# A change to a kernel

A Trainium2 kernel in raw Bass. Each change is traced through the code before it is run; then its result is given, and at the end why.

## The inputs

From the reference program:

~~~python
kernel_name = 'mk_adj_preln_d4_adj_128_f2ca2a'
~~~

The reference program's inputs, by name, type and shape:

~~~text
x: float32 [64, 256, 128]
adj: float32 [64, 256, 256]
L0_gnn_W: float32 [128, 128]
L0_gnn_b: float32 [128]
L1_gnn_att_w: float32 [256]
L1_gnn_att_b: float32 []
L2_gnn_W1: float32 [256, 128]
L2_gnn_b1: float32 [128]
L2_gnn_g1: float32 [128]
L2_gnn_be1: float32 [128]
L2_gnn_W2: float32 [256, 128]
L2_gnn_b2: float32 [128]
L2_gnn_g2: float32 [128]
L2_gnn_be2: float32 [128]
L3_gnn_ws0: float32 [128, 128]
L3_gnn_bs0: float32 [128]
L3_gnn_wd0: float32 [128, 128]
L3_gnn_bd0: float32 [128]
L3_gnn_wn0: float32 [128, 128]
L3_gnn_bn0: float32 [128]
L3_gnn_wu0: float32 [384, 128]
L3_gnn_bu0: float32 [128]
L3_gnn_ws1: float32 [128, 128]
L3_gnn_bs1: float32 [128]
L3_gnn_wd1: float32 [128, 128]
L3_gnn_bd1: float32 [128]
L3_gnn_wn1: float32 [128, 128]
L3_gnn_bn1: float32 [128]
L3_gnn_wu1: float32 [384, 128]
L3_gnn_bu1: float32 [128]
L3_gnn_ws2: float32 [256, 128]
L3_gnn_bs2: float32 [128]
L3_gnn_wd2: float32 [256, 128]
L3_gnn_bd2: float32 [128]
L3_gnn_wn2: float32 [256, 128]
L3_gnn_bn2: float32 [128]
L3_gnn_wu2: float32 [384, 128]
L3_gnn_bu2: float32 [128]
L3_gnn_ws3: float32 [384, 128]
L3_gnn_bs3: float32 [128]
L3_gnn_wd3: float32 [384, 128]
L3_gnn_bd3: float32 [128]
L3_gnn_wn3: float32 [384, 128]
L3_gnn_bn3: float32 [128]
L3_gnn_wu3: float32 [384, 128]
L3_gnn_bu3: float32 [128]
~~~

## The kernel

This version passes the check below. Parts that the changes do not touch are left out, as marked.

~~~python
from contextlib import ExitStack
import concourse.bass as bass
from concourse import mybir
P = 128
ALU = mybir.AluOpType
ACT = mybir.ActivationFunctionType
AX = mybir.AxisListType
F32 = mybir.dt.float32
BF16 = mybir.dt.bfloat16
I32 = mybir.dt.int32
U32 = mybir.dt.uint32
B, N, D = 64, 256, 128
NB = N // P
GB = 4
GROUPS = B // GB
# ... lines 16 to 158 left out
UNITS = GB * NB
HALF = UNITS // 2
BY_ACT = 6
LOWEST = -3.4028235e38
RING = 4
L3_SLOT = (0, 1, 2, 2, 2)
def of(b):
    return slice(b * NB, (b + 1) * NB)
# ... lines 167 to 180 left out
def network(nc, w, keep, out):
    with ExitStack() as stack:
# ... lines 183 to 186 left out
        adj_l0 = plan.sb("adj_l0", [P, UNITS, N])
        adjT = plan.sb("adjT", [P, GB, NB, N])
        adj_x = plan.sb("adj_x", [P, UNITS, N])
        adj_l3 = plan.sb("adj_l3", [P, GB, NB, N])
        cols = plan.sb("cols", [P, UNITS, 4, 32])
        sign_sums = plan.sb("sign_sums", [P, 2, B * NB])
        value = plan.sb("value", [P, UNITS, SLOTS])
        indexT = plan.sb("indexT", [P, CHUNKS, UNITS * P], BF16)
        parts = plan.sb("parts", [P, UNITS, 3, D], BF16)
        own = plan.sb("own", [P, UNITS, D])
        hT2 = plan.sb("hT2", [P, GB, N])
        h3 = plan.sb("h3", [P, GB, NB, D])
        W1c, b1c = keep["W1"], bc["L2_gnn_b1"]
# ... lines 200 to 204 left out
        signs = junk
# ... lines 206 to 212 left out
        aggT = plan.view("aggT", [P, GB, N], at)
# ... lines 214 to 241 left out
        degree_eps = plan.sb("degree_eps", [P, UNITS])
        norm = plan.sb("norm", [P, UNITS])
# ... lines 244 to 246 left out
        var = plan.sb("var", [P, UNITS])
        rstd = plan.sb("rstd", [P, UNITS])
# ... lines 249 to 258 left out
        needed_g = plan.sb("needed_g", [1, 1])
        n_slots = plan.sb("n_slots", [1, GROUPS], I32)
        top = plan.sb("top", [P, UNITS, 8])
# ... lines 262 to 266 left out
        nvar = plan.sb("nvar", [P, UNITS])
        nrstd = plan.sb("nrstd", [P, UNITS])
# ... lines 269 to 278 left out
        names = ("consts", "w1_ready",
                 "degree_ready", "eps_ready", "norm_ready", "var0_ready", "rstd0_ready", "hn_ready", "adj_turned",
                 "adjT_kept", "sum_made", "sum_kept", "out_made", "z0_low_ready", "exp_ready", "x0_ready", "var1_ready",
                 "rstd1_ready", "abs_step", "signed",
# ... lines 283 to 285 left out
                 "u_clipped", "artanh_ready", "sigmoid_ready", "gated", "c_ready", "s_made", "s_read", "norm2_ready",
# ... lines 287 to 293 stand in the diff
                 "mv3_ready", "var3_ready", "rstd3_ready", "h3_ready", "h3_turned", "h3_kept", "adj3_turned",
                 "adjT3_kept", "row_squared", "col_squared", "summed3", "clamped3", "inv_ready", "norms_spread",
                 "scaled3", "sd_made", "sd_kept", "f_made", "f_kept", "f_turned", "x_ready")
        sem = {n: s.sem(n) for n in names}
# ... lines 298 to 308 left out
        ps_agg = flat_agg.rearrange("p (b n) -> p b n", b=GB)
        ps_m = [t[:].rearrange("p c (u d) -> p (c u) d", d=D) for t in (bank_b, bank_c)]
# ... lines 311 to 314 left out
        ps_out = [bank_d[:, i, N:2 * N] for i in range(2)]
# ... lines 316 to 321 stand in the diff
        def _(sp):
            def load(dst, z, done):
                for b in range(GB):
                    sp.dma_start(dst(b), w["adj"][bass.ds(z * GB + b, 1)].rearrange(
                        "b (k p) j -> p (b k) j", p=P)).then_inc(done[b], 16)
            def load_l0(z):
                load(lambda b: adj_l0[:, of(b)], z, adj_in)
            def load_x(z):
                sp.wait_ge(sem["var0_ready"], z)
# ... lines 331 to 345 left out
                    sp.wait_ge(sem["signed"], (g + 3) * (2 * UNITS))
# ... lines 347 to 367 left out
            sp.wait_ge(sem["signed"], 2 * UNITS)
# ... lines 369 to 382 left out
        def _(pool):
# ... lines 384 to 395 left out
            minus_half = neg_half[:, 0:UNITS]
            count = pool.alloc_register("before_pool")
# ... lines 398 to 401 left out
            def layer0_powers(z_):
                pool.wait_ge(sem["var0_ready"], z_ + 1)
                nc.gpsimd.tensor_tensor(rstd[:], var[:], minus_half, ALU.pow).then_inc(sem["rstd0_ready"], 1)
                pool.wait_ge(sem["eps_ready"], z_ + 1)
                nc.gpsimd.tensor_tensor(norm[:], degree_eps[:], minus_half, ALU.pow).then_inc(sem["norm_ready"], 1)
            def layer1_rstd(z_):
                pool.wait_ge(sem["var1_ready"], z_ + 1)
                nc.gpsimd.tensor_tensor(rstd[:], var[:], minus_half, ALU.pow).then_inc(sem["rstd1_ready"], 1)
            def split_m(a):
                done = pool.snap(a * GB)
                pool.wait_ge(sem["nvar_ready"], a + 1)
# ... lines 413 to 432 stand in the diff
                    units = slice(half_ * HALF, (half_ + 1) * HALF)
                    pool.wait_ge(sem["z_made"], steps * 2 + (half_ + 1))
                    nc.gpsimd.tensor_tensor(z[par][:, units], z[par][:, units], wide(bc["L2_gnn_be1"])[:, units],
                                            ALU.add).then_inc(sem["z_ready"], 1)
# ... lines 437 to 442 left out
                def pool_step(par, step, slot, first=False):
                    for half_ in range(2):
                        units = slice(half_ * HALF, (half_ + 1) * HALF)
# ... lines 446 to 459 left out
                after = pool.snap(count)
                shift(1, after, 0)
                shift(1, after, 1)
                diagonals(1, after, pool.snap(pairs * 2 - 1))
            def mix(g, l1=True, l0=True, l3=True, u=True):
                a, z_, t = g + 1, g + 2, g - 1
                if l1:
                    done = pool.snap(a * GB)
# ... lines 468 to 485 stand in the diff
                        nc.gpsimd.tensor_tensor(gate[:, b], gate[:, b], adjT[:, b].rearrange("p k n -> p (k n)"),
                                                ALU.mult).then_inc(sem["gated"], 1)
                    for b in range(GB):
                        pool.wait_ge(sem["ln_ready"], done + (b + 1))
                        nc.gpsimd.tensor_tensor(total[:, b], pair[:, b, 0], pair[:, b, 1], ALU.add).then_inc(sem["total_ready"], 1)
                if u:
                    pool.wait_ge(sem["mv3_ready"], g + 1)
                    pool.sem_inc(keep["held"], 1)
                    nc.gpsimd.tensor_scalar(var3[:], mv3[:, :, 1], LN_EPS, 1.0, ALU.add, ALU.mult).then_inc(sem["var3_ready"], 1)
                    pool.wait_ge(sem["var3_ready"], g + 1)
                    nc.gpsimd.tensor_tensor(rstd3[:], var3[:], minus_half, ALU.pow).then_inc(sem["rstd3_ready"], 1)
                if l1:
                    pool.wait_ge(sem["norm2_ready"], a + 1)
                    nc.gpsimd.tensor_tensor(small["norm1"][:], small["norm2c"][:], half[:], ALU.pow).then_inc(sem["norm1_ready"], 1)
# ... lines 500 to 514 left out
            mix(GROUPS - 1, l1=False, l0=False)
            mix(GROUPS, l1=False, l0=False, u=False)
        @block.scalar
        def _(act):
            count = act.alloc_register("before_act")
# ... lines 520 to 535 stand in the diff
                    for k in range(NB):
                        u = b * NB + k
                        if u >= 2:
                            act.wait_ge(sem["abs_step"], z_ * UNITS + (u - 1))
                        nc.scalar.activation(junk[:, u % 2], adj_l0[:, u], ACT.Abs,
                                             accum_out=degree[:, u:u + 1]).then_inc(sem["abs_step"], 1)
                act.wait_ge(sem["abs_step"], z_ * UNITS + UNITS)
                act.sem_inc(sem["degree_ready"], 1)
# ... lines 544 to 547 left out
            def layer0_keep_sums(z_):
                for i in range(2):
                    act.wait_ge(sem["sum_made"], z_ * GB + (2 * i + 2))
                    nc.scalar.activation(sumT[:, 2 * i:2 * i + 2], bank_a[:, i].rearrange("p (b n) -> p b n", b=2),
                                         ACT.Copy).then_inc(sem["sum_kept"], 1)
# ... lines 553 to 556 left out
            def squares(t, b):
                act.wait_ge(adj3_in[b], t * 16 + 16)
                for k in range(NB):
                    act.wait_ge(sem["row_squared"], t * UNITS + (b * NB + k))
                    nc.scalar.activation(junk3[:, 0], adj_l3[:, b, k], ACT.Square,
                                         accum_out=sums[:, b, 0, k:k + 1]).then_inc(sem["row_squared"], 1)
                act.wait_ge(sem["adj3_turned"], t * GB + (b + 1))
                for k in range(NB):
                    act.wait_ge(sem["col_squared"], t * UNITS + (b * NB + k))
                    nc.scalar.activation(junk3[:, 1], ps_l3[b % 2][:, k], ACT.Square,
                                         accum_out=sums[:, b, 1, k:k + 1]).then_inc(sem["col_squared"], 1)
                nc.scalar.activation(adjT3[:, b], ps_l3[b % 2], ACT.Copy).then_inc(sem["adjT3_kept"], 1)
            def keep_sd(t, l, b):
                act.wait_ge(sem["sd_made"], t * (4 * GB) + (l * GB + b + 1))
                if l == 0:
                    act.wait_ge(x_stored[b], t * 16)
                nc.scalar.activation(sd[:, b], ps_l3[b % 2], ACT.Copy).then_inc(sem["sd_kept"], 1)
            def keep_f(t, l, b):
                act.wait_ge(sem["f_made"], t * (4 * GB) + (l * GB + b + 1))
                nc.scalar.activation(fT[:, b, L3_SLOT[l + 1]], ps_f[b % 2], ACT.Tanh,
                                     bias=keep["l3_c"][:, l:l + 1]).then_inc(sem["f_kept"], 1)
            def seed(par, half_):
                units = slice(half_ * HALF, (half_ + 1) * HALF)
                nc.scalar.activation(ps_m[par][:, units], own[:, units], ACT.Copy).then_inc(sem["seeded"], 1)
# ... lines 581 to 592 stand in the diff
                act.wait_ge(sem["onehot_ready"], first_ahead + 1)
# ... lines 594 to 611 stand in the diff
                    seed(par, 0)
# ... lines 613 to 619 stand in the diff
                    units = slice(half_ * HALF, (half_ + 1) * HALF)
                    act.wait_ge(sem["z_ready"], steps * 2 + (half_ + 1))
                    act.wait_ge(sem["summed"], steps * 2 + (half_ + 1))
                    nc.scalar.activation(msg[par][:, units], z[par][:, units], ACT.Gelu).then_inc(sem["msg_ready"], 1)
# ... lines 624 to 648 left out
                after = act.snap(count)
# ... lines 650 to 653 left out
                act.wait_ge(sem["onehot_ready"], after + (g * 2 + 2))
            def mix(g, l1=True, l0=True, l3=True, u=True):
                a, z_, t = g + 1, g + 2, g - 1
                def keep_rows(i):
                    act.wait_ge(sem["cols_turned"], a * 2 + (i + 1))
                    for q in range(4):
                        ins = nc.scalar.activation(rows[0:RANKS, 2 * i:2 * i + 2, q],
                                                   bank_a[32 * q:32 * q + RANKS, i].rearrange("p (b n) -> p b n", b=2), ACT.Copy)
                    ins.then_inc(sem["rows_kept"], 1)
# ... lines 663 to 711 stand in the diff
                    act.preload_act_table_set(LN_EXP_TABLES)
# ... lines 713 to 716 left out
                    if l0:
                        act.wait_ge(sem["gated"], a * GB + GB)
                for b in range(GB):
                    if l0:
# ... lines 721 to 738 stand in the diff
                        nc.scalar.activation(pair[:, b, 1], pair[:, b, 0], ACT.Ln, bias=1.0, scale=-1.0)
                        nc.scalar.activation(pair[:, b, 0], pair[:, b, 0], ACT.Ln, bias=1.0).then_inc(sem["artanh_ready"], 1)
                if l0:
                    layer0_exp(z_)
# ... lines 743 to 765 stand in the diff
# ... lines 766 to 769 left out
            with act.Fori(1, GROUPS - 2) as g:
# ... lines 771 to 778 left out
        def _(dve):
# ... lines 780 to 792 left out
            count = dve.alloc_register("before_dve")
# ... lines 794 to 813 left out
            def layer0_stats(z_):
                dve.wait_ge(x_in, z_ * 16 + 16)
                dve.sem_inc(keep["held"], 1)
# ... lines 817 to 825 stand in the diff
                    v.tensor_scalar(normed[:, u], xg[:, u], mv0[:, u, 0:1], rstd[:, u:u + 1], ALU.subtract, ALU.mult)
                dve.drain()
            def layer0_scaled(z_):
                dve.wait_ge(sem["norm_ready"], z_ + 1)
                for b in range(GB):
                    for u in range(b * NB, (b + 1) * NB):
                        ins = v.tensor_scalar(hn[:, u], normed[:, u], 0.0, norm[:, u:u + 1], ALU.max, ALU.mult)
                    ins.then_inc(sem["hn_ready"], 1)
            def layer0_z(z_):
# ... lines 835 to 845 left out
            def layer0_finish(z_):
                xg = nodes(z_)
                for b in range(GB):
                    dve.wait_ge(sem["exp_ready"], z_ * GB + (b + 1))
                    v.scalar_tensor_tensor(xg[:, of(b)], z0_low[:, of(b)], -1.0, normed[:, of(b)], ALU.add, ALU.add)\
                        .then_inc(sem["x0_ready"], 1)
                dve.wait_ge(sem["x0_ready"], z_ * GB + GB)
                dve.sem_inc(keep["held"], 1)
                layernorm_sums(xg, stats, mv)
                dve.drain()
                v.tensor_scalar(var[:], mv[:, :, 1], LN_EPS, None, ALU.add).then_inc(sem["var1_ready"], 1)
            def needed_slots(a):
                dve.wait_ge(sem["signed"], a * (2 * UNITS) + 2 * UNITS)
# ... lines 859 to 861 left out
                v.scalar_tensor_tensor(needed[:], negatives[:], float(N), sign_sums[:, 0, group], ALU.mult, ALU.add)
                dve.drain()
                v.tensor_reduce(needed_p[:], needed[:], AX.X, ALU.max).then_inc(sem["needed_ready"], 1)
            def keep_slots(a):
# ... lines 866 to 872 stand in the diff
                these = slice(part_ * HALF, (part_ + 1) * HALF)
# ... lines 874 to 881 stand in the diff
                    for u in units:
# ... lines 883 to 892 stand in the diff
                dve.drain()
                v.tensor_scalar(nvar[:], nmv[:, :, 1], LN_EPS, None, ALU.add).then_inc(sem["nvar_ready"], 1)
                dve.wait_ge(sem["nrstd_ready"], a + 1)
# ... lines 896 to 908 stand in the diff
                    for u in range(half_ * HALF, (half_ + 1) * HALF):
                        ins = v.scalar_tensor_tensor(z[par][:, u], ps_m[par][:, u], prstd[:, u:u + 1],
# ... lines 911 to 935 left out
                after = dve.snap(count)
# ... lines 937 to 941 left out
            def mix(g, l1=True, l0=True, l3=True, u=True):
# ... lines 943 to 992 left out
                                    ALU.add).then_inc(sem["upd_read"], 1)
# ... lines 994 to 996 left out
                    v.tensor_scalar(nvar[:], nmv[:, :, 1], LN_EPS, None, ALU.add).then_inc(sem["upd_var_ready"], 1)
                def update_normed():
                    dve.wait_ge(sem["upd_rstd_ready"], g + 1)
# ... lines 1000 to 1019 left out
                def clamp_norms(i):
                    dve.wait_ge(sem["col_squared"], t * UNITS + (i + 1) * (UNITS // 2))
                    v.tensor_scalar(clamped[:, 2 * i:2 * i + 2], sums[:, 2 * i:2 * i + 2], 1e-24, None,
                                    ALU.max).then_inc(sem["clamped3"], 1)
# ... lines 1024 to 1030 left out
                def clamp_pair(b):
                    dve.wait_ge(sem["pair_made"], a * GB + (b + 1))
                    v.tensor_scalar(pair[:, b, 0], bank_b[:, 0], -2.0, MIN_NORM, ALU.mult, ALU.max).then_inc(sem["square_ready"], 1)
                    dve.wait_ge(sem["square_ready"], a * GB + (b + 1))
                    v.tensor_tensor(pair[:, b, 1], pair[:, b, 0], bank_b[:, 1], ALU.add).then_inc(sem["pair_read"], 1)
                def clamp_den(b):
                    dve.wait_ge(sem["pair_read"], a * GB + (b + 1))
                    v.tensor_scalar(pair[:, b, 1], pair[:, b, 1], MIN_NORM, None, ALU.max).then_inc(sem["pair_clamped"], 1)
# ... lines 1039 to 1043 left out
                def clip():
                    for b in range(GB):
                        dve.wait_ge(sem["s_ready"], a * GB + (b + 1))
                        v.tensor_scalar(pair[:, b, 0], pair[:, b, 0], MAX_TANH, None, ALU.min).then_inc(sem["u_clipped"], 1)
# ... lines 1048 to 1126 left out
                def store_output(b):
                    dve.wait_ge(sem["f_turned"], t * GB + (b + 1))
                    first = dve.snap((t % RING) * GB + b)
                    v.tensor_tensor(xout[:, b, :, 0], ring[:, bass.ds(first, 1)].rearrange("p a k d -> p (a k) d"),
                                    ps_out[b % 2].rearrange("p (k d) -> p k d", k=NB),
                                    ALU.add).then_inc(sem["x_ready"], 1)
# ... lines 1133 to 1207 stand in the diff
            mix(0, l3=False)
            with dve.Fori(1, GROUPS - 2) as g:
# ... lines 1210 to 1217 left out
        def _(pe):
            pe.wait_ge(sem["consts"], 1)
            pe.wait_ge(sem["w1_ready"], 1)
            count = pe.alloc_register("before_pe")
# ... lines 1222 to 1244 left out
            def spread_out(slot):
                for c in range(2):
                    ins = nc.tensor.matmul(bank_a[:, c], ident16[:, bass.ds(slot % P, 1)].broadcast_to((P, P)),
                                           indexT[:, bass.ds(slot // P, 1), c * 512:(c + 1) * 512].rearrange("p a n -> p (a n)"),
                                           start=True, stop=True)
                ins.then_inc(sem["spread_made"], 1)
            def slots(g):
                for b in range(2):
# ... lines 1253 to 1259 stand in the diff
                    pe.wait_ge(sem["seeded"], number * 2 + (half_ + 1))
# ... lines 1261 to 1277 left out
                first_ahead = pe.snap(before + g * 2)
                pe.wait_ge(sem["parts_ready"], g * GB + GB)
# ... lines 1280 to 1307 left out
                ins.then_inc(sem["agg_done"], 1)
            def mix(g, l1=True, l0=True, l3=True, u=True):
# ... lines 1310 to 1329 left out
                def spread_norms(b):
                    pe.wait_ge(sem["inv_ready"], t * 2 + (b // 2 + 1))
                    if b >= 2:
                        pe.wait_ge(sem["scaled3"], t * GB + (b - 1))
                    for q in range(2):
                        for k in range(NB):
                            ins = nc.tensor.transpose(ps_norms[b % 2][:, q, k * P:(k + 1) * P],
                                                      inv[:, b, q, k:k + 1].broadcast_to((P, P)), ident[:])
                    ins.then_inc(sem["norms_spread"], 1)
# ... lines 1339 to 1380 left out
                    pe.wait_ge(sem["agg_kept"], g + 1)
# ... lines 1382 to 1388 left out
                def turn_h():
                    if u:
                        pe.wait_ge(sem["spread_kept"], after + (g + 1) * 2)
                        pe.wait_ge(sem["spread_made"], after + (g + 1) * 3)
                    for b in range(GB):
                        pe.wait_ge(sem["h_ready"], a * GB + (b + 1))
                        for k in range(NB):
                            ins = nc.tensor.transpose(quarter(b)[:, k * P:(k + 1) * P], h[:, b * NB + k, 0:D], ident[:])
                        ins.then_inc(sem["h_turned"], 1)
# ... lines 1398 to 1417 left out
                def gate_logits(b):
                    pe.wait_ge(sem["rows_kept"], a * 2 + 2 if b else a * 2 + 1)
                    if b >= 2:
                        pe.wait_ge(sem["sigmoid_ready"], a * GB + (b - 1))
                    for kj in range(NB):
                        ins = nc.tensor.matmul(bank_a[:, b % 2, kj * N:(kj + 1) * N], rows[0:RANKS, b, 2, kj * P:(kj + 1) * P],
                                               rows[0:RANKS, b, 0], start=True, stop=True)
                    ins.then_inc(sem["gate_made"], 1)
                def pair_terms(b):
# ... lines 1427 to 1436 left out
                def support(b):
# ... lines 1438 to 1444 left out
                    for ki in range(NB):
                        for kj in range(NB):
                            ins = nc.tensor.matmul(ps_s[b][:, ki * (D + 1):(ki + 1) * (D + 1)],
# ... lines 1448 to 1455 stand in the diff
                        if c:
                            pe.wait_ge(sem["index_kept"], a * CHUNKS + c)
                        for i in range(UNITS):
                            ins = nc.tensor.transpose(ps_spread[:, i * P:(i + 1) * P], index[:, i, c * P:(c + 1) * P], ident[:])
# ... lines 1460 to 1465 stand in the diff
                    ins.then_inc(sem["h2_turned"], 1)
                    pe.wait_ge(sem["spread_kept"], first_ahead + 1)
                    spread_out(1)
                    pe.wait_ge(sem["h2_kept"], a + 1)
                    if l3:
# ... lines 1471 to 1481 stand in the diff
                                                   start=True, stop=False, skip_group_check=True)
                    ins.then_inc(sem["bits_set"], 1)
                if u or l3:
                    pe.wait_ge(sem["z_made"], after * 2 + 2)
# ... lines 1486 to 1497 stand in the diff
                    turn_adjacency(3)
# ... lines 1499 to 1520 stand in the diff
                    for b in range(GB):
                        l3_sd(1, b)
                for b in range(GB):
                    if l0:
# ... lines 1525 to 1535 left out
                if l3:
                    l3_sd(2, 2)
                    l3_sd(2, 3)
                if l0:
                    for b in range(GB):
                        layer0_out(z_, b)
# ... lines 1542 to 1559 stand in the diff
                        turn_output(b)
                if l1:
# ... lines 1562 to 1567 stand in the diff
                layer0_sum(0, b)
# ... lines 1569 to 1618 left out
~~~

## The check

Each version is built for the chip and then run in the instruction-level simulator with its race detector on. The run must end, and the outputs must be finite and agree with the reference within bounds. A version can fail by a data race, a semaphore race, a deadlock, NaN or inf, wrong values, a read of memory that it has not written, or a refusal by the build. The simulator fills memory that was never written with NaN and refuses most reads of bytes that still belong to an earlier tile.

## Change 1, to the kernel above

~~~diff
--- before.py
+++ after.py
@@ -287,7 +287,7 @@
                  "norm1_ready", "targ_ready", "th_ready", "x1_ready",
                  "needed_ready", "needed_turned", "slots_ready", "index_ready", "index_turned", "index_kept",
                  "nvar_ready", "nrstd_ready", "normed_ready", "h2_turned", "h2_kept", "m_made", "own_ready", "hi_ready",
-                 "rest1_ready", "mid_ready", "rest2_ready", "parts_ready", "bits_set", "seeded",
+                 "rest_ready", "mid_ready", "parts_ready", "bits_set", "seeded",
                  "spread_made", "spread_kept", "onehot_ready", "gathered", "stats_done", "pvar_ready", "prstd_ready",
                  "diag_ready", "diag2_ready", "summed", "z_made", "z_ready", "msg_ready", "agg_done", "agg_kept",
                  "upd_made", "upd_read", "upd_var_ready", "upd_rstd_ready", "upd_scaled", "upd_shifted", "x2_ready",
@@ -316,6 +316,8 @@
         block = stack.enter_context(nc.Block())
         def quarter(b):
             return bank_a[:, b // 2, (b % 2) * N:(b % 2) * N + N]
+        def node_terms(b):
+            return ps_m[1 - b // 2][:, (b % 2) * 4:(b % 2) * 4 + 4].rearrange("p (k t) d -> p k t d", t=2)
         def wide(t):
             return t[:].rearrange("p (a d) -> p a d", a=1).broadcast_to((P, UNITS, D))
         @block.sync
@@ -413,20 +415,13 @@
                 nc.gpsimd.tensor_tensor(nrstd[:], nvar[:], minus_half, ALU.pow).then_inc(sem["nrstd_ready"], 1)
                 for b in range(GB):
                     units = of(b)
-                    pool.wait_ge(sem["hi_ready"], done + (b + 1))
-                    nc.gpsimd.tensor_tensor(m[:, units], m[:, units], parts[:, units, 0],
-                                            ALU.subtract).then_inc(sem["rest1_ready"], 1)
-                    nc.gpsimd.tensor_tensor(own[:, units], own[:, units], b1c[:].rearrange(
-                        "p (a d) -> p a d", a=1).broadcast_to((P, NB, D)), ALU.add).then_inc(sem["own_ready"], 1)
-                for b in range(GB):
-                    units = of(b)
                     pool.wait_ge(sem["mid_ready"], done + (b + 1))
-                    pool.wait_ge(sem["rest1_ready"], done + (b + 1))
-                    nc.gpsimd.tensor_tensor(m[:, units], m[:, units], parts[:, units, 1],
-                                            ALU.subtract).then_inc(sem["rest2_ready"], 1)
+                    pool.wait_ge(sem["rest_ready"], done + (b + 1))
+                    nc.gpsimd.tensor_tensor(parts[:, units, 2], m[:, units], parts[:, units, 1],
+                                            ALU.subtract).then_inc(sem["parts_ready"], 1)
             def slots(g):
                 pool.wait_ge(sem["slots_ready"], g + 1)
-                n = pool.value_load(n_slots[0:1, bass.ds(g, 1)], min_val=3, max_val=N)
+                n = pool.value_load(n_slots[0:1, bass.ds(g, 1)], min_val=7, max_val=N)
                 pairs = pool.snap((n + 1) // 2)
                 before = pool.snap(count)
                 def shift(par, steps, half_):
@@ -468,18 +463,23 @@
                     pool.wait_ge(sem["pc_ready"], a + 1)
                     nc.gpsimd.tensor_tensor(small["pn"][:], small["pc"][:], half[:], ALU.pow).then_inc(sem["pn_ready"], 1)
                     nc.gpsimd.tensor_tensor(small["rpn"][:], small["pc"][:], minus_half, ALU.pow).then_inc(sem["rpn_ready"], 1)
+                if l0:
+                    pool.wait_ge(sem["var0_ready"], z_ + 1)
+                    nc.gpsimd.tensor_tensor(rstd[:], var[:], minus_half, ALU.pow).then_inc(sem["rstd0_ready"], 1)
+                if u:
+                    pool.wait_ge(sem["upd_var_ready"], g + 1)
+                    nc.gpsimd.tensor_tensor(nrstd[:], nvar[:], minus_half, ALU.pow).then_inc(sem["upd_rstd_ready"], 1)
                 if l3:
                     for i in range(2):
                         pool.wait_ge(sem["clamped3"], t * 2 + (i + 1))
                         nc.gpsimd.tensor_tensor(inv[:, 2 * i:2 * i + 2], clamped[:, 2 * i:2 * i + 2], neg_half[:, 0:4 * NB].rearrange(
                             "p (b a k) -> p b a k", b=2, a=2), ALU.pow).then_inc(sem["inv_ready"], 1)
                 if u:
-                    pool.wait_ge(sem["upd_var_ready"], g + 1)
-                    nc.gpsimd.tensor_tensor(nrstd[:], nvar[:], minus_half, ALU.pow).then_inc(sem["upd_rstd_ready"], 1)
                     pool.wait_ge(sem["upd_scaled"], g + 1)
                     nc.gpsimd.tensor_tensor(scaled[:], scaled[:], wide(bc["L2_gnn_be2"]), ALU.add).then_inc(sem["upd_shifted"], 1)
                 if l0:
-                    layer0_powers(z_)
+                    pool.wait_ge(sem["eps_ready"], z_ + 1)
+                    nc.gpsimd.tensor_tensor(norm[:], degree_eps[:], minus_half, ALU.pow).then_inc(sem["norm_ready"], 1)
                 if l1:
                     for b in range(GB):
                         pool.wait_ge(sem["sigmoid_ready"], done + (b + 1))
@@ -520,16 +520,15 @@
             act.sem_inc(sem["msg_ready"], 6)
             act.sem_inc(sem["diag_ready"], 1)
             act.reg_mov(count, 0)
-            def count_signs(z_):
-                for u in range(UNITS):
-                    if u >= 1:
-                        act.wait_ge(sem["signed"], (z_ * UNITS + (u - 1)) * 2 + 2)
-                    where = bass.ds(z_ * UNITS + u, 1)
-                    nc.scalar.activation(signs[:, 0], adj_l0[:, u], ACT.Sign,
-                                         accum_out=sign_sums[:, 0, where]).then_inc(sem["signed"], 1)
-                    act.wait_ge(sem["signed"], (z_ * UNITS + u) * 2 + 1)
-                    nc.scalar.activation(signs[:, 1], signs[:, 0], ACT.Square,
-                                         accum_out=sign_sums[:, 1, where]).then_inc(sem["signed"], 1)
+            def count_signs(z_, u):
+                if u >= 1:
+                    act.wait_ge(sem["signed"], (z_ * UNITS + (u - 1)) * 2 + 2)
+                where = bass.ds(z_ * UNITS + u, 1)
+                nc.scalar.activation(signs[:, 0], adj_l0[:, u], ACT.Sign,
+                                     accum_out=sign_sums[:, 0, where]).then_inc(sem["signed"], 1)
+                act.wait_ge(sem["signed"], (z_ * UNITS + u) * 2 + 1)
+                nc.scalar.activation(signs[:, 1], signs[:, 0], ACT.Square,
+                                     accum_out=sign_sums[:, 1, where]).then_inc(sem["signed"], 1)
             def layer0_degrees(z_):
                 for b in range(GB):
                     act.wait_ge(adj_in[b], z_ * 16 + 16)
@@ -581,12 +580,13 @@
             def keep_spread(g, ahead):
                 act.wait_ge(sem["spread_made"], ahead + (g + 1))
                 nc.scalar.activation(spread[:], ps_spread, ACT.Copy).then_inc(sem["spread_kept"], 1)
-            def start_slots(g, before):
-                first_ahead = act.snap(before + g * 2)
+            def keep_index(g, before):
                 for c in range(CHUNKS):
                     act.wait_ge(sem["index_turned"], g * CHUNKS + (c + 1))
                     nc.scalar.activation(indexT[:, c], ps_spread, ACT.Copy).then_inc(sem["index_kept"], 1)
-                keep_spread(g, first_ahead)
+                keep_spread(g, act.snap(before + g * 2))
+            def start_slots(g, before):
+                first_ahead = act.snap(before + g * 2)
                 act.wait_ge(sem["h2_turned"], g + 1)
                 nc.scalar.activation(hT2[:], ps_m[0].rearrange("p (b k) d -> p b (k d)", b=GB), ACT.Relu)\
                     .then_inc(sem["h2_kept"], 1)
@@ -594,18 +594,20 @@
                 keep_spread(g, first_ahead + 1)
             def split_m(a):
                 done = act.snap(a * GB)
-                for b in range(GB):
-                    units = of(b)
-                    pm = ps_m[b // 2][:, (b % 2) * 4:(b % 2) * 4 + 4].rearrange("p (k t) d -> p k t d", t=2)
+                def keep_hi(b):
                     act.wait_ge(sem["m_made"], done + (b + 1))
-                    nc.scalar.activation(m[:, units], pm[:, :, 0], ACT.Copy)
-                    nc.scalar.activation(own[:, units], pm[:, :, 1], ACT.Copy)
-                    nc.scalar.activation(parts[:, units, 0], pm[:, :, 0], ACT.Copy).then_inc(sem["hi_ready"], 1)
-                for i, (wait, then) in enumerate((("rest1_ready", "mid_ready"), ("rest2_ready", "parts_ready"))):
-                    for b in range(GB):
-                        units = of(b)
-                        act.wait_ge(sem[wait], done + (b + 1))
-                        nc.scalar.activation(parts[:, units, i + 1], m[:, units], ACT.Copy).then_inc(sem[then], 1)
+                    nc.scalar.activation(parts[:, of(b), 0], node_terms(b)[:, :, 0], ACT.Copy).then_inc(sem["hi_ready"], 1)
+                def keep_mid(b):
+                    act.wait_ge(sem["rest_ready"], done + (b + 1))
+                    nc.scalar.activation(parts[:, of(b), 1], m[:, of(b)], ACT.Copy).then_inc(sem["mid_ready"], 1)
+                keep_hi(0)
+                keep_hi(1)
+                keep_mid(0)
+                keep_hi(2)
+                keep_mid(1)
+                keep_hi(3)
+                keep_mid(2)
+                keep_mid(3)
                 act.wait_ge(sem["bits_set"], a + 1)
                 act.wait_ge(sem["own_ready"], done + GB)
                 for par in range(2):
@@ -613,7 +615,7 @@
                     seed(par, 1)
             def slots(g):
                 act.wait_ge(sem["slots_ready"], g + 1)
-                n = act.value_load(n_slots[0:1, bass.ds(g, 1)], min_val=3, max_val=N)
+                n = act.value_load(n_slots[0:1, bass.ds(g, 1)], min_val=7, max_val=N)
                 pairs = act.snap((n + 1) // 2)
                 before = act.snap(count)
                 def gelu(par, steps, half_):
@@ -663,49 +665,54 @@
                 def sigmoid(b):
                     act.wait_ge(sem["gate_made"], a * GB + (b + 1))
                     nc.scalar.activation(gate[:, b], bank_a[:, b % 2], ACT.Sigmoid).then_inc(sem["sigmoid_ready"], 1)
+                def signs_of(units):
+                    for i in units:
+                        count_signs(z_, i)
                 if l3:
                     for i in range(2):
                         act.wait_ge(sem["h3_turned"], t * 2 + (i + 1))
                         nc.scalar.activation(fT[:, 2 * i:2 * i + 2, 0], bank_c[:, i].rearrange("p (b n) -> p b n", b=2),
                                              ACT.Copy).then_inc(sem["h3_kept"], 1)
-                if u:
-                    act.wait_ge(sem["agg_done"], g + 1)
-                    nc.scalar.activation(aggT[:], ps_agg, ACT.Copy).then_inc(sem["agg_kept"], 1)
-                if l3:
-                    squares(t, 0)
-                    squares(t, 1)
                 if l1:
                     for i in range(2):
                         act.wait_ge(sem["h_turned"], a * GB + (2 * i + 2))
                         nc.scalar.activation(hT[:, 2 * i:2 * i + 2], bank_a[:, i].rearrange("p (b n) -> p b n", b=2),
                                              ACT.Copy).then_inc(sem["hT_kept"], 1)
-                if l3:
-                    squares(t, 2)
-                    squares(t, 3)
+                if u:
+                    act.wait_ge(sem["agg_done"], g + 1)
+                    nc.scalar.activation(aggT[:], ps_agg, ACT.Copy).then_inc(sem["agg_kept"], 1)
                 if l1:
                     act.preload_act_table_set(LN_EXP_TABLES)
                     act.wait_ge(sem["u_ready"], a + 1)
                     nc.scalar.activation(small["ln_a"][:], small["u"][:], ACT.Ln, bias=1.0)
                     nc.scalar.activation(small["ln_b"][:], small["u"][:], ACT.Ln, bias=1.0, scale=-1.0).then_inc(sem["lns_ready"], 1)
-                if l0:
-                    layer0_degrees(z_)
-                if l3:
-                    for b in range(GB):
-                        keep_sd(t, 0, b)
+                if l3:
+                    for b in range(GB):
+                        squares(t, b)
+                    keep_sd(t, 0, 0)
+                    keep_sd(t, 0, 1)
                 if l1:
                     keep_rows(0)
                     keep_rows(1)
+                if l3:
+                    keep_sd(t, 0, 2)
+                    keep_sd(t, 0, 3)
+                if l0:
+                    layer0_degrees(z_)
+                if l1:
                     act.preload_act_table_set(SIGMOID_TABLES)
+                    sigmoid(0)
+                    sigmoid(1)
                 else:
                     act.preload_act_table_set(GELU_TABLES)
-                for b in range(GB):
-                    if l1:
-                        sigmoid(b)
-                    if l3 and b >= 2:
-                        keep_f(t, 0, b - 2)
-                if l3:
-                    keep_f(t, 0, 2)
-                    keep_f(t, 0, 3)
+                if l0:
+                    signs_of(range(0, 4))
+                if l1:
+                    sigmoid(2)
+                    sigmoid(3)
+                if l3:
+                    for b in range(GB):
+                        keep_f(t, 0, b)
                     for b in range(GB):
                         keep_sd(t, 1, b)
                 if l1:
@@ -721,18 +728,22 @@
                         layer0_keep_adjT(z_, b)
                     if l3:
                         keep_f(t, 1, b)
-                if l3:
-                    keep_sd(t, 2, 0)
-                    keep_sd(t, 2, 1)
-                    keep_sd(t, 2, 2)
-                    keep_sd(t, 2, 3)
-                if l0:
-                    layer0_keep_sums(z_)
                 if l1:
                     for b in range(GB):
                         act.wait_ge(sem["diff_ready"], a * GB + (b + 1))
                         nc.scalar.activation(pair[:, b, 0], pair[:, b, 0], ACT.Exp, scale=0.5).then_inc(sem["s_ready"], 1)
                         nc.scalar.activation(total[:, b], total[:, b], ACT.Exp, scale=-0.5).then_inc(sem["coef_ready"], 1)
+                if l3:
+                    keep_sd(t, 2, 0)
+                    keep_sd(t, 2, 1)
+                if l0:
+                    layer0_keep_sums(z_)
+                if l3:
+                    keep_sd(t, 2, 2)
+                    keep_sd(t, 2, 3)
+                    for b in range(GB):
+                        keep_f(t, 2, b)
+                if l1:
                     act.preload_act_table_set(LN_EXP_TABLES)
                     for b in range(GB):
                         act.wait_ge(sem["u_clipped"], a * GB + (b + 1))
@@ -743,23 +754,22 @@
                 act.preload_act_table_set(GELU_TABLES)
                 if l3:
                     for b in range(GB):
-                        keep_f(t, 2, b)
-                        if b >= 2:
-                            keep_sd(t, 3, b - 2)
-                    keep_sd(t, 3, 2)
-                    keep_sd(t, 3, 3)
-                if l0:
-                    count_signs(z_)
-                if l3:
-                    for b in range(GB):
-                        keep_f(t, 3, b)
+                        keep_sd(t, 3, b)
+                if l0:
+                    signs_of(range(4, UNITS))
                 if l1:
                     act.wait_ge(sem["targ_ready"], a + 1)
                     nc.scalar.activation(small["th"][:], small["targ"][:], ACT.Tanh).then_inc(sem["th_ready"], 1)
+                    keep_index(a, act.snap(count))
+                if l3:
+                    for b in range(GB):
+                        keep_f(t, 3, b)
+                if l1:
                     start_slots(a, act.snap(count))
                     split_m(a)
             layer0_degrees(0)
-            count_signs(0)
+            for u in range(UNITS):
+                count_signs(0, u)
             for b in range(GB):
                 layer0_keep_adjT(0, b)
             layer0_keep_sums(0)
@@ -817,9 +827,10 @@
                 layernorm_sums(nodes(z_), stats, mv0)
                 dve.drain()
                 v.tensor_scalar(var[:], mv0[:, :, 1], LN_EPS, None, ALU.add).then_inc(sem["var0_ready"], 1)
-            def layer0_normed(z_):
+            def layer0_eps(z_):
                 dve.wait_ge(sem["degree_ready"], z_ + 1)
                 v.tensor_scalar(degree_eps[:], degree[:], L0_EPS, None, ALU.add).then_inc(sem["eps_ready"], 1)
+            def layer0_normed(z_):
                 dve.wait_ge(sem["rstd0_ready"], z_ + 1)
                 xg = nodes(z_)
                 for u in range(UNITS):
@@ -866,7 +877,7 @@
                 dve.wait_ge(sem["needed_turned"], a + 1)
                 v.tensor_reduce(needed_g[:], bank_b[0:1, 1, 0:P], AX.X, ALU.max)
                 dve.drain()
-                v.tensor_scalar(n_slots[0:1, bass.ds(a, 1)], needed_g[:], 3.0, float(N), ALU.max, ALU.min)
+                v.tensor_scalar(n_slots[0:1, bass.ds(a, 1)], needed_g[:], 7.0, float(N), ALU.max, ALU.min)
                 dve.drain().then_inc(sem["slots_ready"], 1)
             def take_slots(a, part_):
                 units = range(part_ * HALF, (part_ + 1) * HALF)
@@ -874,8 +885,9 @@
                 for b in range(part_ * 2, part_ * 2 + 2):
                     dve.wait_ge(adjx_in[b], a * 16 + 16)
                 dve.sem_inc(keep["held"], 1)
-                n = dve.value_load(n_slots[0:1, bass.ds(a, 1)], min_val=3, max_val=N)
-                with dve.Fori(0, ((n + 1) // 2 * 2 + 10) // 8) as r:
+                n = dve.value_load(n_slots[0:1, bass.ds(a, 1)], min_val=7, max_val=N)
+                full = dve.snap(((n + 1) // 2 * 2 + 10) // 8 - 1)
+                def eight(r, more):
                     for u in units:
                         v.max(top[:, u], adj_x[:, u])
                     dve.drain()
@@ -883,10 +895,14 @@
                         v.max_index(top_at[:, u], top[:, u], adj_x[:, u])
                     v.tensor_copy(value[:, these, bass.ds(r * 8, 8)], top[:, these])
                     dve.drain()
-                    for u in units:
-                        v.match_replace(adj_x[:, u], top[:, u], adj_x[:, u], LOWEST)
+                    if more:
+                        for u in units:
+                            v.match_replace(adj_x[:, u], top[:, u], adj_x[:, u], LOWEST)
                     v.tensor_copy(index[:, these, bass.ds(r * 8, 8)], top_at[:, these])
                     dve.drain()
+                with dve.Fori(0, full) as r:
+                    eight(r, True)
+                eight(full, False)
             def normalise_nodes(a):
                 xg = nodes(a)
                 layernorm_sums(xg, nstats, nmv)
@@ -896,13 +912,20 @@
                 for u in range(UNITS):
                     v.tensor_scalar(normed[:, u], xg[:, u], nmv[:, u, 0:1], nrstd[:, u:u + 1], ALU.subtract, ALU.mult)
                 dve.drain().then_inc(sem["normed_ready"], 1)
+            def split_nodes(a):
+                for b in range(GB):
+                    dve.wait_ge(sem["hi_ready"], a * GB + (b + 1))
+                    v.tensor_tensor(m[:, of(b)], node_terms(b)[:, :, 0], parts[:, of(b), 0],
+                                    ALU.subtract).then_inc(sem["rest_ready"], 1)
+                    v.tensor_tensor(own[:, of(b)], node_terms(b)[:, :, 1], b1c[:].rearrange(
+                        "p (a d) -> p a d", a=1).broadcast_to((P, NB, D)), ALU.add).then_inc(sem["own_ready"], 1)
             def pick(ahead, par):
                 dve.wait_ge(sem["spread_kept"], ahead + 1)
                 for k in range(NB):
                     ins = v.tensor_scalar(onehot[:, par, k], spread[:], node_of[:, k:k + 1], None, ALU.is_equal)
                 ins.then_inc(sem["onehot_ready"], 1)
             def slots(g):
-                n = dve.value_load(n_slots[0:1, bass.ds(g, 1)], min_val=3, max_val=N)
+                n = dve.value_load(n_slots[0:1, bass.ds(g, 1)], min_val=7, max_val=N)
                 pairs = dve.snap((n + 1) // 2)
                 before = dve.snap(count)
                 def normalise(par, half_):
@@ -1133,75 +1156,75 @@
                 if l1:
                     first_features()
                     needed_slots(a)
+                if l0:
+                    layer0_stats(z_)
+                if l1:
                     dve.wait_ge(sem["pn_ready"], a + 1)
                     v.tensor_scalar(sm["u"], sm["pn"], MAX_TANH, None, ALU.min).then_inc(sem["u_ready"], 1)
                 if u:
                     update_stats()
+                if l1:
+                    node_scale()
+                    keep_slots(a)
                 if l3:
                     clamp_norms(0)
-                if l1:
-                    keep_slots(a)
-                    node_scale()
-                if l3:
                     clamp_norms(1)
                 if u:
                     update_normed()
-                if l1:
-                    clamp_pair(0)
-                if l0:
-                    layer0_stats(z_)
-                if l1:
-                    clamp_den(0)
+                if l0:
+                    layer0_normed(z_)
                 if l3:
                     scale_adjacency(0)
                     scale_adjacency(1)
                 if l1:
-                    clamp_pair(1)
-                if l0:
-                    layer0_normed(z_)
-                if l1:
-                    clamp_den(1)
+                    clamp_pair(0)
+                    clamp_den(0)
                 if l3:
                     scale_adjacency(2)
                     scale_adjacency(3)
-                if l1:
-                    clamp_pair(2)
-                if l0:
-                    layer0_scaled(z_)
-                if l1:
-                    clamp_den(2)
-                    clamp_pair(3)
+                if l0:
+                    layer0_eps(z_)
+                if l1:
+                    clamp_pair(1)
+                    clamp_den(1)
                 if u:
                     update_x()
                 if l1:
+                    clamp_pair(2)
+                    clamp_den(2)
+                if l0:
+                    layer0_scaled(z_)
+                if l1:
+                    clamp_pair(3)
                     clamp_den(3)
                     take_slots(a, 0)
                     ratios()
                 if u:
                     last_features()
                 if l1:
-                    clip()
                     take_slots(a, 1)
                     dve.drain().then_inc(sem["index_ready"], 1)
+                    clip()
                 if l0:
                     layer0_z(z_)
                 if l1:
                     coefficients()
+                if l0:
+                    layer0_finish(z_)
+                if l1:
                     tangents()
-                if l0:
-                    layer0_finish(z_)
-                if l1:
                     move()
-                if l3:
-                    for b in range(GB):
-                        store_output(b)
-                if l1:
                     after = dve.snap(count)
                     first_ahead = dve.snap(after + a * 2)
                     normalise_nodes(a)
                     pick(first_ahead, 0)
+                if l3:
+                    for b in range(GB):
+                        store_output(b)
+                if l1:
+                    split_nodes(a)
                     pick(first_ahead + 1, 1)
-            for piece in (layer0_stats, layer0_normed, layer0_scaled, layer0_z, layer0_finish):
+            for piece in (layer0_stats, layer0_eps, layer0_normed, layer0_scaled, layer0_z, layer0_finish):
                 piece(0)
             mix(-1, l3=False, u=False)
             slots(0)
@@ -1253,7 +1276,7 @@
                     nc.tensor.matmul(bank_d[:, b], zero16[:, 0:P], zero16[:], start=True, stop=False, skip_group_check=True)
                 pe.sem_inc(keep["held"], 1)
                 pe.wait_ge(sem["slots_ready"], g + 1)
-                n = pe.value_load(n_slots[0:1, bass.ds(g, 1)], min_val=3, max_val=N)
+                n = pe.value_load(n_slots[0:1, bass.ds(g, 1)], min_val=7, max_val=N)
                 pairs = pe.snap((n + 1) // 2)
                 before = pe.snap(count)
                 def gather(par, number, half_):
@@ -1448,8 +1471,7 @@
                                                    pair[:, b, 0, kj * N + ki * P:kj * N + (ki + 1) * P],
                                                    h[:, b * NB + kj], start=kj == 0, stop=kj == NB - 1)
                     ins.then_inc(sem["s_made"], 1)
-                def start_slots():
-                    first_ahead = pe.snap(after + a * 2)
+                def turn_index():
                     pe.wait_ge(sem["s_read"], a + 1)
                     pe.wait_ge(sem["index_ready"], a + 1)
                     for c in range(CHUNKS):
@@ -1460,6 +1482,8 @@
                         ins.then_inc(sem["index_turned"], 1)
                     pe.wait_ge(sem["index_kept"], a * CHUNKS + CHUNKS)
                     spread_out(0)
+                def start_slots():
+                    first_ahead = pe.snap(after + a * 2)
                     pe.wait_ge(sem["normed_ready"], a + 1)
                     for i in range(UNITS):
                         ins = nc.tensor.transpose(ps_m[0][:, i], normed[:, i], ident[:])
@@ -1471,11 +1495,10 @@
                         pe.wait_ge(sem["sd_kept"], (t + 1) * (4 * GB))
                     for b in range(GB):
                         for k in range(NB):
-                            lane = (b % 2) * 4 + 2 * k
-                            ins = nc.tensor.matmul(ps_m[b // 2][:, lane:lane + 2], hT2[:, b, k * P:(k + 1) * P], W1c[:],
+                            ins = nc.tensor.matmul(node_terms(b)[:, k], hT2[:, b, k * P:(k + 1) * P], W1c[:],
                                                    start=True, stop=True)
                         ins.then_inc(sem["m_made"], 1)
-                    pe.wait_ge(sem["hi_ready"], a * GB + GB)
+                    pe.wait_ge(sem["own_ready"], a * GB + GB)
                     for i in range(2):
                         for c in range(2):
                             ins = nc.tensor.matmul(ps_m[i][:, c * HALF:(c + 1) * HALF], zero16[:, 0:P], zero16[:],
@@ -1486,12 +1509,14 @@
                 if l3:
                     pe.wait_ge(sem["h3_ready"], t + 1)
                     turn_features()
+                if l1:
+                    turn_h()
+                if l3:
                     turn_adjacency(0)
                     turn_adjacency(1)
                 if u:
                     update()
                 if l1:
-                    turn_h()
                     attention()
                 if l3:
                     turn_adjacency(2)
@@ -1499,22 +1524,34 @@
                 if u:
                     pe.wait_ge(sem["upd_read"], g + 1)
                 if l3:
-                    for b in range(GB):
-                        l3_sd(0, b)
+                    l3_sd(0, 0)
+                    l3_sd(0, 1)
                 if l1:
                     turn_cols()
                 if l3:
                     spread_norms(0)
                     spread_norms(1)
-                for b in range(GB):
-                    if l1:
-                        gate_logits(b)
-                        pair_terms(b)
-                    if l3:
-                        if b < 2:
-                            spread_norms(b + 2)
-                        else:
-                            l3_f(0, b - 2)
+                if l1:
+                    gate_logits(0)
+                    pair_terms(0)
+                    gate_logits(1)
+                if l3:
+                    l3_sd(0, 2)
+                    l3_sd(0, 3)
+                    spread_norms(2)
+                    spread_norms(3)
+                if l1:
+                    pair_terms(1)
+                    gate_logits(2)
+                    gate_logits(3)
+                if l3:
+                    l3_f(0, 0)
+                if l1:
+                    pair_terms(2)
+                if l3:
+                    l3_f(0, 1)
+                if l1:
+                    pair_terms(3)
                 if l3:
                     l3_f(0, 2)
                     l3_f(0, 3)
@@ -1542,18 +1579,17 @@
                 if l3:
                     for b in range(GB):
                         l3_f(2, b)
-                if l1:
-                    support(0)
-                    support(1)
-                if l3:
                     l3_sd(3, 0)
                     l3_sd(3, 1)
                 if l1:
-                    support(2)
-                    support(3)
+                    for b in range(GB):
+                        support(b)
                 if l3:
                     l3_sd(3, 2)
                     l3_sd(3, 3)
+                if l1:
+                    turn_index()
+                if l3:
                     for b in range(GB):
                         l3_f(3, b)
                     for b in range(GB):
@@ -1562,6 +1598,8 @@
                     start_slots()
                 if l3:
                     pe.wait_ge(sem["x_ready"], t * GB + GB)
+                elif u:
+                    pe.wait_ge(sem["upd_read"], g + 1)
             for b in range(GB):
                 layer0_turn(0, b)
             for b in range(GB):
~~~

### Trace

1. The diff in order, facts only.
- Semaphores: `rest1_ready` and `rest2_ready` go, `rest_ready` is added.
- `node_terms(b)` puts b = 0, 1 in `ps_m[1]` (bank_c) and b = 2, 3 in `ps_m[0]` (bank_b).
- Pool `split_m`: now writes `parts[:, units, 2]`. `m - hi` and `own + b1c` leave Pool.
- `min_val` goes from 3 to 7 in Pool, ACT, DVE (two places) and PE. The clamp goes from 3.0 to 7.0.
- Pool mix: rstd0 and upd_rstd move ahead of `inv`; norm stays later.
- ACT: `count_signs` is per unit. `start_slots` splits into `keep_index` and the rest. `split_m` is rewritten and the mix reordered.
- DVE: `layer0_eps` is separate, `take_slots` peels its last round, `split_nodes` is new, and the mix is reordered.
- PE: `turn_index` splits off, node terms change banks, `own_ready` replaces `hi_ready`, and the mix is reordered.

2. Slot count. n = 7: pairs = 4, (8+10)//8 = 2 rounds, full = 1; the loop runs r = 0 and the peeled round is r = 1. n = 8: the same. n = 256: 266//8 = 33, full = 32, last columns 256..263, the same 33 rounds as before. With a minimum of 7, `full` never reaches 0. The peeled round skips only `match_replace`, whose result nothing later in that half reads; each half of the units runs its own rounds. All printed `value_load` bounds agree with the clamp.

3. Node-term banks. One b takes 4 lanes × 128 × 4 B = 2048 B, exactly one bank. Does ACT meet DVE in a bank? ACT reads bank b in `keep_hi(b)` and increments `hi_ready`; DVE waits `hi_ready >= a*GB + (b + 1)` before it reads that bank. ACT's next read is another bank, so the two never share one. The Trainium skill's PSUM page says even two reads in one bank and quadrant collide, so this wait is what matters.
Writing b = 2, 3 replaces the transposes in `ps_m[0]`; PE waits `h2_kept` first. Writing b = 0, 1 in bank_c follows the `sd_kept (t+1)*(4*GB)` wait.

4. Clearing after the split. PE now waits `own_ready >= a*GB + GB`. The last own instruction (b = 3) follows every DVE read of the banks, and each of those follows its `hi_ready`. VectorE's queue is strict FIFO. So both engines' reads precede the zero matmuls, and ACT seeds after `bits_set` and `own_ready`.

5. Values of the split. hi = bf16(PSUM); m = PSUM − hi on DVE; mid = bf16(m) on ACT after `rest_ready`; low = m − mid on Pool, written as bf16. The old third part was a bf16 copy of the same difference. Pool touches only SBUF (`m`, `parts`), and each DVE instruction has one PSUM tensor input. `parts_ready` still rises 4 per group, as PE's `g*GB + GB` expects.
ACT runs hi0, hi1, mid0, hi2, mid1, hi3, mid2, mid3. DVE needs only hi(b) for rest(b), so no circle arises.

6. Index and spread. Can PE's earlier `turn_index` block? It waits `s_read` and `index_ready`. DVE gives `index_ready` after the second `take_slots`, and `tangents` needs `support`, which PE issued earlier. ACT reaches `keep_index` after `targ_ready`. Counts: `index_kept` CHUNKS per group, `spread_made` before+3g+1 in `keep_index`, then before+3g+2 in `start_slots`, with `onehot_ready` still between the two writes of `spread`. PE goes on to `l3_f(3)`; ACT reaches `keep_f(3)` right after `keep_index`. `store_output` precedes `split_nodes` on DVE, and PE's `turn_output` precedes `start_slots`. This chain runs forward.

7. First part of the mix, by waits. PE `l3_sd(0, 2)` follows gate 0, pair 0 and gate 1; ACT does sd 0, 1, then rows, then sd 2, 3, so PE's gate finds its rows. ACT's degrees follow, then sigmoid 0, 1. PE's gate 2 waits `sigmoid_ready` +1, which is reachable. `spread_norms(2)` waits `scaled3` +1 and DVE has run scale 0, 1 before clamp_pair(0). DVE scale 2, 3 come after clamp_den(0); PE has issued pair 0 and spreads 2, 3 by then.
Pool: var0 (DVE early), upd_var, clamped3, upd_scaled, eps, norm. DVE produces them as stats, update_stats, clamps, update_normed, eps, and only then waits `upd_shifted` and `norm_ready`. No circle there.

8. Second part. ACT waits `diff_ready` before sd(2). `ratios` on DVE follows `take_slots(a, 0)`, which needs nothing ACT does later. `clip` then waits `s_ready`, already issued. `keep_f(2)` now precedes `u_clipped`; PE reaches `l3_f(2)` through `layer0_out`, whose `sum_kept` ACT has given. PE's support comes after l3_sd(3, 1), whose banks ACT's sd(2, 3) frees. The inner waits of `support` and `layer0_out` are left out.

9. Buffers with moved accesses. `hT` is now written before ACT waits `agg_done`: could it share bytes with slot buffers? `h_turned` comes from PE transposes issued after the aggregation, and matmuls complete in program order, so PE's earlier reads are done.
`signs = junk`: unit 0 follows the full `abs_step` wait; the next degrees pass follows `u_ready`, which DVE issues after `needed_slots` waited for all 16 signs. The load of the next `adj_l0` still waits the full `(g+3)*16`.
`var`: the early stats follow `first_features`; whether that waits `rstd1_ready` is in unprinted lines. `degree_eps` and `norm` keep their pairing, and the prologue now calls `layer0_eps` before `layer0_normed`.

10. `keep_slots` now follows `node_scale`. It reads `bank_b[0:1, 1, 0:P]`, and `pair_terms(0)` later writes bank_b. Formerly, the columns from `node_scale` would have come behind that read. Does PE still have an order with it? The head of `pair_terms`, where such a wait would stand, is left out, as is `node_scale`. No printed line proves a race or excludes one. This stays the main open point.

11. Weighing. The printed waits form a forward order, counts match, the split's banks are guarded and the numbers are the same. The riskiest new access is DVE reading `node_terms` beside ACT and PE; `dve.wait_ge(sem["hi_ready"], ...)` and PE's `own_ready` wait close it. The unproved one is the slot-count read in bank_b against the pair matmuls, which would be a data race. The forecast is a pass.

Verdict before the run: it passes the check (chance of passing: 66 in 100).

### Result

The version failed with a data race.

~~~text
PsumBankConflict: PSUM bank conflict (core 0): PE WRITE(n_bank_b) and the earlier DVE READ(n_bank_b) both use PSUM bank 3, partitions 0-31, and nothing orders them: the earlier instruction is DVE instruction #193 and engine PE is only synchronized with DVE instructions through #192.
Prior Instruction I-4529 : DVE TensorReduce wait:S[n_needed_turned]>=1 out=[dt.float32@v_needed_g_492_set:[[1, 1], [1, 1]]] in=[dt.float32@n_bank_b_set+512:[[1024, 1], [1, 128]]] op=AluOpType.max axis=AxisListType.X 
Current Instruction I-8257 :  PE Matmult out=[dt.float32@n_bank_b_set+512:[[1024, 128], [1, 256]]] in=[dt.bfloat16@v_rows_436_set:[[4096, 21], [1, 256]], dt.bfloat16@v_rows_436_set+768:[[4096, 21], [1, 128]]] start_tensor_calc=True stop_tensor_calc=True tile_size=(32, 128) tile_position=(0, 0) 
~~~

## Trying a fix

Step 10 left this point open: DVE #193, the `max` over `bank_b[0:1, 1, 0:P]` in `keep_slots`, races the rows matmul of `pair_terms`. PE knows DVE through #192, likely `node_scale`, now issued first. `slots_ready` follows the read's drain; waiting on it keeps the new order.

~~~diff
--- before.py
+++ after.py
@@ -1534,4 +1534,5 @@
                 if l1:
                     gate_logits(0)
+                    pe.wait_ge(sem["slots_ready"], a + 1)
                     pair_terms(0)
                     gate_logits(1)
~~~

`keep_slots(a)` raises `slots_ready` to a + 1 after draining the bank read, so `pair_terms(0)` and every later pair matmul follow it. The older order ran `keep_slots` before `node_scale`, so `needed_turned` should not depend on a pair matmul and no circle is expected. The wait adds no count. The remaining risk is a second fault in the large reordering, likely in banks shared by left-out helpers. Chance of passing: 80 in 100.

The patched version passed the check.

The run confirms that ordering `pair_terms(0)` behind `slots_ready` removes the conflict and that no circle arises; it does not show whose #192 was, and the patched version was not run on a chip. The patch cures the fault and keeps the new DVE order. PE also waits for the clamp and drain in `keep_slots`, which the conflict does not need. An increment on the `v.tensor_reduce` itself, awaited there, would ask for less.

## Why change 1 failed

The deciding rule is on the Trainium skill's PSUM page: accesses by two engines to one bank and quadrant must be ordered, since the chip does not arbitrate; it raises `PSUM_COLLISION` and colliding reads mostly get wrong data. Before the change, the signal on the way through `turn_cols` and `rows_kept`, likely from `node_scale`, followed the read. A chip's timing may hide the fault.

The trace in hindsight. Step 10 found the exact read, the exact bank and the lost order, and its "No printed line proves a race or excludes one" is true, since the body of `pair_terms` is left out; it stopped short of listing the signals that follow the read. The false step is 11: it ranked the `node_terms` read as the riskiest new access and forecast a pass, though no printed wait ordered the slot-count read that it had itself called unproved.

The printed code could settle more. The message's `needed_turned]>=1` is a = 0, so `mix(-1, l3=False, u=False)`. There, after `keep_slots(a)`, DVE runs only `layer0_normed`, which shows no increment, and then `clamp_pair(0)`, which itself waits `pair_made`. So only `slots_ready` could carry the order, and in the failing version every printed wait on it by Pool, ACT and PE stands in `slots`. The patched version adds one before `pair_terms(0)` and passes.

To carry over. When a reorder moves a PSUM read behind the instruction whose signal another engine awaits, list every increment on or after the read that the other engine could await before its next write to the bank, in each call and first in the shortest, such as `mix(-1, l3=False, u=False)`; if that engine awaits none of them before the write, directly or through another engine, the order is gone.
